# A change to a kernel

A Trainium2 kernel in raw Bass. Each change is traced through the code before it is run; then its result is given, and at the end why.

## The inputs

From the reference program:

~~~python
kernel_name = 'mk_recurrent_d1_jaxref_r2_4894c2'
_drawn_inputs = setup_inputs
def setup_inputs(seed: int=0):
    np.random.seed(seed)
    _w = jnp.asarray
    def _L0_attn_setup():
        import jax, jax.numpy as jnp
        import numpy as np
        LN_EPS = 1e-05
        key = jax.random.key(seed)
        ks = jax.random.split(key, 5)
        B, S, E, H = (4, 512, 512, 16)
        sd = E ** (-0.5)
        return {'x': jax.random.normal(ks[0], (B, S, E), jnp.float32), 'Wq': jax.random.normal(ks[1], (E, E), jnp.float32) * sd, 'Wk': jax.random.normal(ks[2], (E, E), jnp.float32) * sd, 'Wv': jax.random.normal(ks[3], (E, E), jnp.float32) * sd, 'bias_table': jax.random.normal(ks[4], (2 * S - 1, H), jnp.float32) * 0.02, 'ln_gamma': jnp.ones((E,), jnp.float32), 'ln_beta': jnp.zeros((E,), jnp.float32)}
    _L0_attn_in = _L0_attn_setup()
    def _L0_ffn_setup():
        import jax, jax.numpy as jnp
        import numpy as np
        import math
        BETA = 0.9
        THRESHOLD = 1.0
        NUM_STEPS = 5
        ALPHA = 2.0
        @jax.custom_vjp
        def spike_fn(u):
            return (u > 0).astype(u.dtype)
        def _spike_fwd(u):
            return (spike_fn(u), u)
        def _spike_bwd(u, g):
            s = jnp.pi / 2.0 * ALPHA * u
            return (g * (ALPHA / 2.0) / (1.0 + s * s),)
        spike_fn.defvjp(_spike_fwd, _spike_bwd)
        key = jax.random.key(seed)
        k1, k2, k3 = jax.random.split(key, 3)
        n_embd = 512
        x = jax.random.normal(k1, (4, 1024, n_embd), dtype=jnp.float32)
        W_fc = jax.random.normal(k2, (4 * n_embd, n_embd), dtype=jnp.float32) / math.sqrt(n_embd)
        W_proj = jax.random.normal(k3, (n_embd, 4 * n_embd), dtype=jnp.float32) / math.sqrt(4 * n_embd)
        return {'x': x, 'W_fc': W_fc, 'W_proj': W_proj}
    _L0_ffn_in = _L0_ffn_setup()
    _d = {'L0_attn_x': _L0_attn_in['x'], 'L0_attn_Wq': _L0_attn_in['Wq'], 'L0_attn_Wk': _L0_attn_in['Wk'], 'L0_attn_Wv': _L0_attn_in['Wv'], 'L0_attn_bias_table': _L0_attn_in['bias_table'], 'L0_attn_ln_gamma': _L0_attn_in['ln_gamma'], 'L0_attn_ln_beta': _L0_attn_in['ln_beta'], 'L0_ffn_W_fc': _L0_ffn_in['W_fc'], 'L0_ffn_W_proj': _L0_ffn_in['W_proj']}
    _x0 = _d['L0_attn_x']
    _d['L0_attn_x'] = jax.random.normal(jax.random.fold_in(jax.random.key(seed), 1), (8, 1024, 512), dtype=_x0.dtype)
    del _x0
    return _d
def setup_inputs(seed=0):
    import zlib
    import numpy as np
    out = dict(_drawn_inputs(seed))
    spreads = {'L0_attn_ln_gamma': (1.0, 0.2), 'L0_attn_ln_beta': (0.0, 0.1)}
    factors = {'L0_attn_Wq': 6.036, 'L0_attn_Wk': 5.863}
    for name, (base, spread) in spreads.items():
        noise = np.random.default_rng([zlib.crc32(name.encode()), seed]).standard_normal(out[name].shape)
        drawn = base * np.exp(spread * noise) if base else spread * noise
        out[name] = jnp.asarray(drawn.astype(out[name].dtype))
    for name, factor in factors.items():
        out[name] = (out[name] * factor).astype(out[name].dtype)
    return out
~~~

## The kernel

This version passes the check below. Parts that the changes do not touch are left out, as marked.

~~~python
from contextlib import ExitStack
import concourse.bass as bass
from concourse import mybir
ALU = mybir.AluOpType
ACT = mybir.ActivationFunctionType
F32 = mybir.dt.float32
F16 = mybir.dt.float16
BF16 = mybir.dt.bfloat16
I32 = mybir.dt.int32
AX = mybir.AxisListType.X
P = 128
BANK = 512
LN_EPS = 1e-5
STEPS = 5
BETA = 0.9
EXPONENT = 0x7F800000
EXP_LN_SET = 6
# ... lines 18 to 23 stand in the diff
        ins=[], outs=[], act_func_set_id=EXP_LN_SET))
def wait(eng, s, value):
# ... lines 26 to 32 stand in the diff
        sb = lambda name, shape: ctx.enter_context(nc.sbuf_tensor(name, shape, F32))
        self.recurrence_or_probs = sb("recurrence_or_probs", [P, 4, 4, 512])
# ... lines 35 to 42 stand in the diff
        self.sig_done = sem("sig_done")
        self.norm_loaded = sem("norm_loaded")
        self.gate_stored = sem("gate_stored")
# ... lines 46 to 87 stand in the diff
        sb = lambda name, shape, dt: ctx.enter_context(nc.sbuf_tensor(name, shape, dt))
        sem = lambda name: ctx.enter_context(nc.semaphore(name))
        stage_fc = sb("stage_fc", [P, EB, 2048], F32)
        stage_pr = spiking.recurrence_or_probs[:].rearrange("p a b n -> p (a b) n")
        stage_qkv = [spiking.gate_or_tokens[:, 0:4], spiking.gate_or_tokens[:, 4:8], spiking.x_or_gate[:]]
# ... lines 93 to 98 left out
        ps = ctx.enter_context(nc.psum_tensor("ps_norm", [P, 8, BANK], F32))
# ... lines 100 to 129 left out
        def _(sp):
# ... lines 131 to 142 left out
        def _(pool):
            nc.gpsimd.memset(w["ident"][:], 0.0).then_inc(ident_step, 1)
            pool.wait_ge(ident_step, 1)
            nc.gpsimd.affine_select(out=w["ident"][:], in_=w["ident"][:], compare_op=ALU.not_equal, fill=1.0,
                                    base=0, pattern=[[-1, P]], channel_multiplier=1).then_inc(ident_step, 1)
# ... lines 148 to 154 left out
        def _(act):
# ... lines 156 to 160 left out
            def root(which, first, powers):
                act.wait_ge(normed[which], (2, 2, 7)[which])
                last = first + len(powers)
# ... lines 164 to 168 left out
            def hi(which, pieces_of):
# ... lines 170 to 187 left out
        def _(pe):
            def column_sums(n):
                for c in range(4):
                    if n < 4:
                        last = nc.tensor.matmul(ps[:, c, :], ones[:], square[:, n % 2, c * BANK:(c + 1) * BANK],
                                                   start=(n == 0), stop=(n == 3))
                    elif n < 8:
                        last = nc.tensor.matmul(ps[:, 4, :], ones[:], square[:, n % 2, c * BANK:(c + 1) * BANK],
                                                   start=(n == 4 and c == 0), stop=(n == 7 and c == 3))
                    else:
                        last = nc.tensor.matmul(ps[:, n - 3, :], ones[:], square[:, 2 + n % 2, c * BANK:(c + 1) * BANK],
# ... lines 199 to 209 left out
        def _(dve):
# ... lines 211 to 246 left out
            nc.vector.tensor_copy(w["unscale"][:, 1:2], work[:, 10:11]).then_inc(scale_step[QKV], 1)
# ... lines 248 to 260 left out
            nc.vector.scalar_tensor_tensor(w["unscale"][:, 0:1], work[:, 21:22], 1.0 / (16.0 * 256.0), work[:, 9:10],
                                           ALU.mult, ALU.mult).then_inc(scale_step[PROJ], 1)
            lo(7, 11)
def feed_forward(nc, d, w, spiking, NC):
    LAG = 2
    with ExitStack() as ctx:
        sb = lambda name, shape, dt: ctx.enter_context(nc.sbuf_tensor(name, shape, dt))
        pt = lambda name, shape, dt: ctx.enter_context(nc.psum_tensor(name, shape, dt))
        sem = lambda name: ctx.enter_context(nc.semaphore(name))
        ident = w["ident"]
        y_ready, lif, norm_loaded = spiking.y_ready, spiking.lif, spiking.norm_loaded
        x_in = sb("x_in", [P, 4, 512], F32)
        xn = sb("xn", [P, 4, 512], F32)
        xnT = sb("xnT_part", [P, 2, 2, EB, 512], F16)
# ... lines 275 to 279 left out
        hid_part = sb("hid_part", [P, 4, 2, 512], F16)
        y = spiking.y
        ps_y = pt("ps_y", [P, 4, BANK], F32)
        ps_fc = pt("ps_fc", [P, 2, BANK], F32)
# ... lines 284 to 289 stand in the diff
        newton = sem("newton")
        xn_ready = sem("xn_ready")
# ... lines 292 to 294 left out
        xt_stored = sem("xt_stored")
# ... lines 296 to 313 left out
        def _(sp):
            def load_x(c):
                wait(sp, xn_ready, c * 4)
                sp.dma_start(x_in[:], d["x"].rearrange("(c t p) e -> c p t e", p=P, t=4)[c]).then_inc(x_loaded, 16)
            def chunk(c, par, ahead=True):
                sp.wait_ge(xt_hi, c * 4 + 4)
                sp.wait_ge(xt_lo, c * 4 + 4)
                for part in range(2):
                    sp.dma_start(d["xnT"][:, part].rearrange("c (k p) s -> c p k s", p=P)[c],
                                 xnT[:, par, part]).then_inc(xt_stored, 16)
                if ahead:
                    load_x(c + 1)
# ... lines 326 to 333 stand in the diff
                sp.dma_start(dst[:], bass.AP(tensor=d[name].tensor, offset=0, ap=[[0, P], [1, 512]])).then_inc(norm_loaded, 16)
            chunks(sp, chunk, NC - 2)
# ... lines 336 to 341 stand in the diff
                if k == 0:
                    pe.wait_ge(xn_ready, c * 4 + 4)
                n = c * 4 + k
                wait(pe, xt_hi, n - 1)
                wait(pe, xt_lo, n - 1)
                for t in range(4):
                    last = nc.tensor.transpose(ps_t[:, k % 2, t * P:(t + 1) * P], xn[:, t, k * P:(k + 1) * P], ident[:])
                last.then_inc(xt_ps, 1)
            def fc(c, par, f):
# ... lines 351 to 354 left out
                wait(pe, relu_done, n - 1)
                m = 0
                for k in range(EB):
                    for a, b in TERMS:
                        last = nc.tensor.matmul(ps_fc[:, f % 2, :], w["fc"][:, a, k, f * P:(f + 1) * P],
# ... lines 360 to 362 left out
            def proj(c, f):
# ... lines 364 to 366 left out
                for t in range(4):
                    if f == 0:
                        wait(pe, y_ready, (c - 1) * 4 + t + 1)
                    for m, (a, b) in enumerate(TERMS):
                        last = nc.tensor.matmul(ps_y[:, t, :], hid_part[:, f % 4, a, t * P:(t + 1) * P],
# ... lines 372 to 399 left out
        def _(act):
# ... lines 401 to 405 left out
            def part_hi(c, par, k):
# ... lines 407 to 409 left out
                nc.scalar.activation(xnT[:, par, 0, k, :], ps_t[:, k % 2, :], ACT.Copy).then_inc(xt_hi, 1)
            def hid_hi(c, f):
# ... lines 412 to 414 left out
                nc.scalar.activation(hid_part[:, f % 4, 0, :], hid[:, f % 2, :], ACT.Copy).then_inc(hi_done, 1)
            def chunk(c, par, ahead=True):
                first = isinstance(c, int) and c == 0
                for f in range(FB):
# ... lines 419 to 421 left out
                    elif not first:
                        hid_hi(c - 1, FB - 1)
                    if f == 2 and not first:
                        copy_y(c - 1)
# ... lines 426 to 439 stand in the diff
            load_exp_ln_tables(nc, act)
            root(0)
            for k in range(EB):
                part_hi(0, 0, k)
            chunks(act, chunk, NC - 2)
            chunk(NC - 1, (NC - 1) % 2, ahead=False)
            hid_hi(NC - 1, FB - 1)
            copy_y(NC - 1)
        @block.vector
        def _(dve):
            def statistics(c):
                dve.wait_ge(x_loaded, c * 16 + 16)
                for t in range(4):
                    wait(dve, stat_ready, (c - 1) * 9 + t + 5)
                    nc.vector.bn_stats(stats[:, t, :], x_in[:, t, :]).then_inc(stat_ready, 1)
                wait(dve, xn_ready, c * 4)
# ... lines 456 to 480 left out
            def square(c, f):
                n = c * FB + f
                dve.wait_ge(relu_done, n + 1)
                wait(dve, hi_done, n - 1)
                wait(dve, lo_done, n - 1)
                nc.vector.tensor_tensor(hid[:, f % 2, :], relu[:, f % 2, :], relu[:, f % 2, :], ALU.mult).then_inc(sq_done, 1)
            def hid_lo(c, f):
                n = c * FB + f
                dve.wait_ge(hi_done, n + 1)
                nc.vector.tensor_tensor(hid_part[:, f % 4, 1, :], hid[:, f % 2, :], hid_part[:, f % 4, 0, :],
                                        ALU.subtract).then_inc(lo_done, 1)
            def chunk(c, par, ahead=True):
                first = isinstance(c, int) and c == 0
                for f in range(FB):
                    square(c, f)
                    if f:
# ... lines 497 to 506 stand in the diff
                        normalise(c + 1)
                    if ahead and f in (8, 10, 12, 14):
# ... lines 509 to 511 left out
            for k in range(EB):
                part_lo(0, 0, k)
            chunks(dve, chunk, NC - 2)
            chunk(NC - 1, (NC - 1) % 2, ahead=False)
            hid_lo(NC - 1, FB - 1)
HEADS = 16
HD = 32
HG = 4
S = 1024
TB = S // P
SLOT_STEPS = 16
SCALE = 512.0 ** -0.5
TW = S
TABLE_COLS = S - 1 + P
ROWS = 3 * HD
TILE_LAG = 3
WEIGH_LAG = 3
SUBTRACTED = 3
VALUES = {0: (0, 0), 2: (0, 1), 4: (1, 0), 6: (1, 1)}
QUERY_KEYS = {12: (0, 0), 14: (0, 1), 16: (1, 0), 18: (1, 1), 20: (2, 0), 22: (2, 1), 24: (3, 0), 26: (3, 1)}
SUM_VALUES, ROWS_1, ROWS_0, OUT_1, OUT_0 = 8, 10, 27, 28, 30
LAST_OUT_1, LAST_OUT_0, LAST_STATISTICS, LAST_NORMALISE = 20, 23, {24: 0, 25: 1, 26: 2, 27: 3}, {29: 0, 30: 1, 31: 2}
# ... lines 534 to 542 stand in the diff
    NC = 2 * NB
    with ExitStack() as ctx:
        sb = lambda name, shape, dt: ctx.enter_context(nc.sbuf_tensor(name, shape, dt))
        pt = lambda name, shape, dt: ctx.enter_context(nc.psum_tensor(name, shape, dt))
        sem = lambda name: ctx.enter_context(nc.semaphore(name))
        xT = sb("xT", [P, 2, EB, S], F16)
        toep = sb("toep", [P, 2, HG, TW], F32)
        qst = sb("qst", [P, 2, HG, S], F16)
        kst = sb("kst", [P, 2, HG, S], F16)
        nat = sb("nat", [P, 2, 2, S], F16)
        val = sb("val", [P, 2, TB, P], F32)
# ... lines 554 to 568 left out
        gate_t = spiking.x_or_gate
# ... lines 570 to 574 left out
        st_ps = pt("st_ps", [P, 2, BANK], F32)
        acc = pt("acc", [P, BANK], F32)
# ... lines 577 to 582 stand in the diff
        toep_loaded = [sem(f"toep_loaded{i}") for i in range(2)]
        qk_ps = sem("qk_ps")
        qk_hi = sem("qk_hi")
        qk_read = sem("qk_read")
        v_ps = sem("v_ps")
        v_read = sem("v_read")
# ... lines 589 to 594 left out
        rows_read = sem("rows_read")
# ... lines 596 to 604 left out
        tr_read = sem("tr_read")
# ... lines 606 to 626 left out
        class Slot:
# ... lines 628 to 647 left out
            def tile_before(self, k):
                if k:
                    t = self.tiles(k - 1)
                else:
                    fixed = isinstance(self.b, int)
                    t = (self.g, self.par, 2 * (SLOT_STEPS - 1 - TILE_LAG)) if not fixed or 0 <= self.g else None
# ... lines 654 to 657 left out
            return (b, hg - 1) if hg else (b - 1, 3)
        def bias_width(k):
# ... lines 660 to 665 stand in the diff
        @block.sync
        def _(sp):
            tiles = lambda name: d[name].rearrange("(n p) e -> n p e", p=P)
            def load_xT(b):
                for half in range(2):
                    wait(sp, xt_loaded[half], b * 32)
                    for part in range(2):
                        sp.dma_start(xT[:, part, :, half * 512:(half + 1) * 512],
                                     d["xnT"].rearrange("c a (k p) s -> c a p k s", p=P)[b * 2 + half, part]
                                     ).then_inc(xt_loaded[half], 16)
            def load_tile(n):
                wait(sp, fin_step, (n - 3) * 2)
# ... lines 678 to 694 left out
            def load_rows(G, par, half):
                sp.wait_ge(rows_read, G * 2 + half + 1)
                for j in range(HG):
                    sp.dma_start(qst[ROWS:ROWS + SUBTRACTED, par, j, half * 512:(half + 1) * 512],
                                 sub_rows[j * HD:j * HD + SUBTRACTED, half, :]).then_inc(rows_loaded[half], 16)
            def slot(b, hg):
# ... lines 701 to 703 left out
                if s.scores:
                    wait(sp, st_done, g * 64)
                    sp.wait_ge(qk_read, g * 4 + 8)
                    for j in range(HG):
                        rows = slice(j * HD, (j + 1) * HD)
                        for dst, at, src, part in ((qst, 0, 0, 0), (kst, 0, 1, 0), (qst, 1, 0, 0),
                                                   (kst, 1, 1, 1), (qst, 2, 0, 1), (kst, 2, 1, 0)):
                            sp.dma_start(dst[at * HD:(at + 1) * HD, op, j, :], nat[rows, src, part, :]).then_inc(stacked[j], 16)
                if s.new_batch and s.scores:
                    load_toep(s)
                    wait(sp, v_ps, g * 2 + 4)
# ... lines 715 to 721 stand in the diff
                    sp.wait_ge(spiking.gate_stored, NC * 16)
                    for n in range(4):
                        load_tile(n)
                if s.main:
# ... lines 726 to 733 left out
            for j in range(HG):
                known = d["tableT"].shape[1]
                sp.dma_start(far[j * HD:(j + 1) * HD, :], bass.AP(tensor=d["tableT"].tensor, offset=j * known + known - 1,
                                                                 ap=[[0, HD], [HG * known, HG]]),
# ... lines 738 to 742 left out
                store_last(t)
            for i in range(3):
# ... lines 745 to 781 stand in the diff
                for t in range(TB - 1):
                    last = nc.tensor.matmul(misc[:, :TB], val[:, s.par, t, :], before_key[:, t, :],
                                            start=(t == 0), stop=(t == TB - 2))
                last.then_inc(pre_ps, 1)
                last_use[0] = (pre_read, s.g + 1)
            def rows(G, half):
                take_misc()
                pe.wait_ge(sub_step, (G * 2 + half) * 6 + 6)
                for q in range(4):
                    last = nc.tensor.matmul(misc[:, q * P:(q + 1) * P], subT[:, half, q].rearrange("p j r -> p (j r)"),
                                            identh[:], start=True, stop=True)
                last.then_inc(rows_ps, 1)
                last_use[0] = (rows_read, G * 2 + half + 1)
            def transpose_out(g, half):
                take_misc()
                pe.wait_ge(acc_read, g * 2 + half + 1)
                for q in range(4):
                    last = nc.tensor.transpose(misc[:, q * P:(q + 1) * P], outT[:, half, q * P:(q + 1) * P], w["ident"][:])
                last.then_inc(tr_ps, 1)
                last_use[0] = (tr_read, g * 2 + half + 1)
            def score_tile(G, par, i):
# ... lines 803 to 807 left out
                for c in range(2):
                    last = nc.tensor.matmul(s_ps[:, i % 2, c * 512:(c + 1) * 512], qst[0:ROWS, par, j, st * P:(st + 1) * P],
# ... lines 810 to 819 left out
            def weigh(b, hg, k):
# ... lines 821 to 829 left out
                for j in range(HG):
                    last = nc.tensor.matmul(acc[j * HD:(j + 1) * HD, :], val[:, par, tb, j * HD:(j + 1) * HD],
                                            prob[:, k % PROBS, j, :], start=(tb == 0), stop=(tb == 7))
                last.then_inc(pv_done, 1)
            def between(s, h):
# ... lines 835 to 840 left out
                if h == ROWS_1 and s.main:
                    rows(s.g, 1)
                if h in QUERY_KEYS and s.project:
                    project_qk(s, *QUERY_KEYS[h])
                if h == ROWS_0 and s.scores:
                    rows(s.g + 1, 0)
                if h == s.out_0 and s.main:
# ... lines 848 to 854 stand in the diff
                    if s.main:
                        score_t(s, k, 2 * second)
# ... lines 857 to 859 left out
                    if second and (s.main if k >= WEIGH_LAG else s.prev):
                        weigh(*last_weighed(b, hg, h))
                    between(s, h)
            pe.wait_ge(consts, CONSTS)
# ... lines 864 to 868 left out
        def _(act):
            def exp_t(s, k, j):
                n = s.g * 64 + k * 4 + j
                act.wait_ge(st_done, n + 1)
                wait(act, pv_done, s.g * SLOT_STEPS + k - PROBS + 1)
                nc.scalar.activation(prob[:, k % PROBS, j, :], st_ps[:, j % 2, :], ACT.Exp).then_inc(p_done, 1)
            def exp_sum(G, par, i):
# ... lines 876 to 878 left out
                nc.scalar.activation(s_sb[:, i % 4, :], s_sb[:, i % 4, :], ACT.Exp, bias=nmax[:, par, j, st:st + 1], scale=-1.0,
                                     accum_out=den[:, par, j, st:st + 1]).then_inc(sum_done, 1)
            def ln_sums(G, par, half):
                act.wait_ge(sum_done, G * 32 + half * 16 + 16)
                nc.scalar.activation(lnd[:, half], den[:, par, :, half * 4:half * 4 + 4], ACT.Ln).then_inc(ln_done, 1)
            def root(F):
                half = F % 2
                act.wait_ge(fin_stat, F * 9 + 9)
# ... lines 887 to 904 stand in the diff
                        ln_sums(s.g + 1, 1 - s.par, 0)
                    if s.main:
# ... lines 907 to 909 left out
                        exp_sum(*s.tiles(k))
                    if k == 4 and s.finish and s.step == 0:
# ... lines 912 to 920 stand in the diff
        def _(dve):
            def row_max(G, par, i):
# ... lines 923 to 925 left out
                wait(dve, sum_done, n - 3)
                nc.vector.tensor_scalar(s_sb[:, i % 4, :], s_ps[:, i % 2, :], -1.0, None, ALU.mult, ALU.min,
                                        accum_out=nmax[:, par, j, st:st + 1]).then_inc(max_done, 1)
            def take_v(s, c):
                dve.wait_ge(v_ps, s.g * 2 + 2 + c + 1)
                wait(dve, pv_done, s.g * SLOT_STEPS - 4 * (1 - c))
                nc.vector.tensor_scalar(val[:, 1 - s.par, c * 4:c * 4 + 4, :].rearrange("p a n -> p (a n)"), misc[:],
                                        w["unscale"][:, 1:2], None, ALU.mult).then_inc(v_read, 1)
            def take_values(s):
                dve.wait_ge(pre_ps, s.g + 1)
                nc.vector.tensor_scalar(prefix[:, s.par, :], misc[:, :TB], far[:, s.hg:s.hg + 1], None,
                                        ALU.mult).then_inc(pre_read, 1)
            def copy_acc(g, par, half):
                dve.wait_ge(pv_done, g * 16 + half * 8 + 8)
                dve.wait_ge(pre_read, g + 1)
                wait(dve, tr_ps, g * 2 + half - 1)
                nc.vector.tensor_tensor(outT[:, half, :].rearrange("p (q n) -> p q n", q=4),
                                        acc[:].rearrange("p (q n) -> p q n", q=4),
                                        prefix[:, par, half * 4:half * 4 + 4].unsqueeze(2).broadcast_to([P, 4, P]),
                                        ALU.add).then_inc(acc_read, 1)
            def take_qk(g, u):
                n = g * 4 + 8 + u
                which, c = u // 2, u % 2
                factor = SCALE if which == 0 else 1.0
                hi = nat[:, which, 0, c * 512:(c + 1) * 512]
# ... lines 951 to 960 stand in the diff
                wait(dve, rows_loaded[half], G * 64)
                nc.vector.tensor_copy(sub_rows[:, half, :], misc[:]).then_inc(rows_read, 1)
            def take_out(b, hg, half):
                g = b * HG + hg
                dve.wait_ge(tr_ps, g * 2 + half + 1)
                if isinstance(g, int) and g == 0 and half == 0:
                    dve.wait_ge(spiking.gate_stored, NC * 16)
                if hg == 0:
                    wait(dve, out_stored[(b * 2 + half) % 3], (b * 2 + half) // 3 * 64)
                at = (b * 2 + half) % 3 * 4
                nc.vector.tensor_copy(tok[:, at:at + 4, hg * P:(hg + 1) * P],
                                      misc[:].rearrange("p (q e) -> p q e", q=4)).then_inc(tr_read, 1)
# ... lines 973 to 1007 left out
            def finish_last(t):
                F, n = 2 * NB - 1, 8 * NB - 4 + t
                row = tok[:, F % 3 * 4 + t, :]
                nc.vector.scalar_tensor_tensor(row, row, fmv[:, F % 2, t, 0:1], spiking.gamma[:],
                                               ALU.subtract, ALU.mult).then_inc(last_step, 1)
                dve.wait_ge(last_step, t * 4 + 1)
                nc.vector.scalar_tensor_tensor(row, row, frs[:, F % 2, 6, t:t + 1], spiking.beta[:],
                                               ALU.mult, ALU.add).then_inc(last_step, 1)
                dve.wait_ge(last_step, t * 4 + 2)
                dve.wait_ge(fin_loaded[n % 4], (n // 4 + 1) * 32)
                nc.vector.tensor_tensor(row, row, gate_t[:, n % 4, :], ALU.mult).then_inc(last_step, 1)
                dve.wait_ge(last_step, t * 4 + 3)
                nc.vector.tensor_tensor(row, row, x_t[:, n % 4, :], ALU.add).then_inc(last_step, 1)
# ... lines 1021 to 1027 stand in the diff
                if h == ROWS_1 and s.main:
                    take_rows(s.g, 1)
                if h in QUERY_KEYS and QUERY_KEYS[h][1] and s.project:
                    take_qk(s.g, QUERY_KEYS[h][0])
                if h == ROWS_0 and s.scores:
                    take_rows(s.g + 1, 0)
                if h == s.out_0 and s.main:
                    take_out(b, hg, 0)
            def slot(b, hg):
                s = Slot(b, hg)
                for h in range(2 * SLOT_STEPS):
                    k, second = h // 2, h % 2
                    tiles = s.tiles(k)
                    if h == 2 * WEIGH_LAG and s.prev:
# ... lines 1042 to 1050 stand in the diff
                    if s.finish and s.step == 0 and h in STATISTICS:
                        finish_statistics(s.done, STATISTICS[h])
                    if s.finish and h in NORMALISE[s.step]:
                        finish_normalise(s.done, NORMALISE[s.step][h])
                    if s.last and h in LAST_STATISTICS:
                        finish_statistics(NB * 2 - 2, LAST_STATISTICS[h])
                    if s.last and h in LAST_NORMALISE:
                        finish_normalise(NB * 2 - 2, LAST_NORMALISE[h])
# ... lines 1059 to 1071 stand in the diff
            finish_normalise(NB * 2 - 2, 3)
            for t in range(4):
# ... lines 1074 to 1078 left out
        def _(pool):
            def gated(F, t):
# ... lines 1081 to 1084 left out
                nc.gpsimd.tensor_tensor(row, row, gate_t[:, n % 4, :], ALU.mult).then_inc(fin_step, 1)
# ... lines 1086 to 1097 left out
            def subtracted(G, par, half):
                n = G * 2 + half
                base = n * 6
# ... lines 1101 to 1106 left out
                for r in range(2):
# ... lines 1108 to 1110 left out
                    nc.gpsimd.tensor_tensor(sub[:, r + 1], sub[:, r], columns(r), ALU.subtract).then_inc(sub_step, 1)
                pool.wait_ge(sub_step, base + 5)
                nc.gpsimd.tensor_tensor(columns(2), sub[:, 2], unit[:], ALU.mult).then_inc(sub_step, 1)
            def slot(b, hg):
                s = Slot(b, hg)
                for k in range(SLOT_STEPS):
                    if s.main and k >= 1:
                        add_bias(b, hg, k - 1)
                    elif s.prev and k == 0:
                        add_bias(*before(b, hg), SLOT_STEPS - 1)
                    if k == 3 and s.main:
                        subtracted(s.g, s.par, 1)
                    if k == 11 and s.scores:
                        subtracted(s.g + 1, 1 - s.par, 0)
                    if s.finish:
# ... lines 1126 to 1131 stand in the diff
            add_bias(NB - 1, HG - 1, SLOT_STEPS - 1)
            for t in range(4):
                gated(2 * NB - 2, t)
def attention_gated_by_spikes(nc, x, fcT, prT, qT, kT, vT, tableT, gamma, beta, out):
    tokens = x.shape[0]
    xnT = nc.dram_tensor("xnT", [tokens // 512, 2, EB * P, 512], F16).ap()
    gate = nc.dram_tensor("gate", [tokens, EB * P], F32).ap()
# ... lines 1139 to 1142 left out
    with ExitStack() as ctx:
        sb = lambda name, shape, dt: ctx.enter_context(nc.sbuf_tensor(name, shape, dt))
        w = {m: sb(f"w_{m}", [P, 2, EB, 512], F16) for m in "qkv"}
        w["unscale"] = sb("unscale", [P, 4], F32)
        w["ident"] = sb("ident", [P, P], F32)
        spiking = SpikingGate(nc, ctx, d)
        with ExitStack() as first:
            w["fc"] = first.enter_context(nc.sbuf_tensor("w_fc", [P, 2, EB, 2048], F16))
# ... lines 1151 to 1154 left out
def kernel(**inputs):
# ... lines 1156 to 1172 left out
    for name, a in laid_out.items():
        a = _np.ascontiguousarray(a)
        arrays[name] = a
        args.append(nc.dram_tensor(name, a.shape, _mybir.dt.from_np(a.dtype), kind="ExternalInput").ap())
    tokens, width = laid_out["in_x"].shape
    args.append(nc.dram_tensor("result", (tokens, width), _mybir.dt.float32, kind="ExternalOutput").ap())
# ... lines 1179 to 1181 left out
~~~

## The check

Each version is built for the chip and then run in the instruction-level simulator with its race detector on. The run must end, and the outputs must be finite and agree with the reference within bounds. A version can fail by a data race, a semaphore race, a deadlock, NaN or inf, wrong values, a read of memory that it has not written, or a refusal by the build. The simulator fills memory that was never written with NaN and refuses most reads of bytes that still belong to an earlier tile. The race detector takes semaphore waits and drains, with what follows from them, as order. Queue order serves between TensorE's matmuls and transposes, except in the row-tile case below; on another engine it does not order a compute instruction's write after an earlier compute instruction's read, whatever the distance. It also counts as data races, when nothing orders them, two engines on one PSUM bank and 32-partition quadrant, reads included; two matmuls from different row tiles of one tiling mode into one bank and quadrant; and two Pool instructions in which different Q7 cores both read or both write the same 16 partitions, the cores being counted from each operand's start partition. A wait on an engine's compute instruction covers its earlier compute instructions. Most reads of SBUF or PSUM bytes last written under another tensor's name are refused, padding included.

## Change 1, to the kernel above

~~~diff
--- before.py
+++ after.py
@@ -18,6 +18,21 @@
 EB = 4
 FB = 16
 TERMS = ((0, 0), (0, 1), (1, 0))
+def spike_thresholds():
+    def spikes(y):
+        mem, count = 0.0, 0
+        for _ in range(STEPS):
+            mem = BETA * mem + y - (1.0 if mem > 1.0 else 0.0)
+            count += mem > 1.0
+        return count
+    found = []
+    for n in range(1, STEPS + 1):
+        low, high = 0.0, 2.0
+        for _ in range(80):
+            middle = (low + high) / 2
+            low, high = (low, middle) if spikes(middle) >= n else (middle, high)
+        found.append(high)
+    return found
 def load_exp_ln_tables(nc, act):
     act.add_instruction(mybir.InstLoadActFuncSet(
         name=nc.get_next_instruction_name(), engine=mybir.EngineType.Activation,
@@ -26,7 +41,7 @@
     if not (isinstance(value, int) and value <= 0):
         eng.wait_ge(s, value)
 class SpikingGate:
-    STEPS = 14
+    STEPS = STEPS + 1
     def __init__(self, nc, ctx, d):
         self.nc, self.d = nc, d
         sem = lambda name: ctx.enter_context(nc.semaphore(name))
@@ -35,8 +50,11 @@
         self.gate_or_tokens = sb("gate_or_tokens", [P, 12, 512])
         self.x_or_gate = sb("x_or_gate", [P, 4, 512])
         gamma, beta = sb("gamma_row", [P, 512]), sb("beta_row", [P, 512])
-        self.y, self.neg_mem, self.leak, self.spikes = (self.recurrence_or_probs[:, i] for i in range(4))
+        self.y, self.spikes, self.sigmoids = (self.recurrence_or_probs[:, i] for i in range(3))
+        self.thresholds = spike_thresholds()
         self.gate = self.gate_or_tokens[:, 0:4]
+        self.xT_first = self.gate_or_tokens[:, 4:12].rearrange("p a n -> p (a n)").bitcast(F16).rearrange(
+            "p (a k s) -> p a k s", a=2, k=EB)
         self.gamma, self.beta = gamma, beta
         self.y_ready = sem("y_ready")
         self.lif = sem("lif")
@@ -46,42 +64,31 @@
     def store(self, eng, c):
         eng.wait_ge(self.lif, c * self.STEPS + self.STEPS)
         eng.dma_start(self.d["gate"].rearrange("(c t p) e -> c p t e", p=P, t=4)[c], self.gate).then_inc(self.gate_stored, 16)
-    def recurrence(self, c, i):
+    def count_spikes(self, c, i):
         dve = self.nc.vector
-        base = c * self.STEPS
+        wait(dve, self.lif, c * self.STEPS + i)
         if i == 0:
             dve.wait_ge(self.y_ready, c * 4 + 4)
-        wait(dve, self.lif, base + i)
-        if i == 0:
-            op = self.nc.vector.scalar_tensor_tensor(self.leak, self.y, BETA, self.y, ALU.mult, ALU.add)
-        elif i == 1:
-            op = self.nc.vector.scalar_tensor_tensor(self.neg_mem, self.y, 1.0, self.leak, ALU.is_gt, ALU.subtract)
-        elif i == 2:
-            op = self.nc.vector.tensor_scalar(self.spikes, self.y, 1.0, None, ALU.is_gt)
-        elif i < 13:
-            kind = (i - 3) % 3
-            if kind == 0:
-                op = self.nc.vector.scalar_tensor_tensor(self.spikes, self.neg_mem, -1.0, self.spikes, ALU.is_lt, ALU.add)
-            elif kind == 1:
-                op = self.nc.vector.scalar_tensor_tensor(self.leak, self.neg_mem, -BETA, self.y, ALU.mult, ALU.add)
-            else:
-                op = self.nc.vector.scalar_tensor_tensor(self.neg_mem, self.neg_mem, -1.0, self.leak, ALU.is_lt, ALU.subtract)
+            op = self.nc.vector.tensor_scalar(self.spikes, self.y, self.thresholds[0], None, ALU.is_gt)
         else:
-            dve.wait_ge(self.sig_done, c * 3 + 3)
-            wait(dve, self.gate_stored, c * 16)
-            op = self.nc.vector.scalar_tensor_tensor(self.gate, self.spikes, 1.0 / STEPS, self.leak, ALU.mult, ALU.mult)
+            op = self.nc.vector.scalar_tensor_tensor(self.spikes, self.y, self.thresholds[i], self.spikes, ALU.is_gt, ALU.add)
         op.then_inc(self.lif, 1)
+    def gate_chunk(self, c):
+        dve = self.nc.vector
+        dve.wait_ge(self.sig_done, c * 3 + 3)
+        wait(dve, self.gate_stored, c * 16)
+        self.nc.vector.scalar_tensor_tensor(self.gate, self.spikes, 1.0 / STEPS, self.sigmoids, ALU.mult, ALU.mult).then_inc(self.lif, 1)
     def sigmoid(self, c, i):
         act = self.nc.scalar
         if i == 0:
-            act.wait_ge(self.lif, c * self.STEPS + 13)
-            op = self.nc.scalar.activation(self.leak, self.spikes, ACT.Exp, scale=-1.0 / STEPS)
+            act.wait_ge(self.lif, c * self.STEPS + STEPS)
+            op = self.nc.scalar.activation(self.sigmoids, self.spikes, ACT.Exp, scale=-1.0 / STEPS)
         else:
             act.wait_ge(self.sig_done, c * 3 + i)
             if i == 1:
-                op = self.nc.scalar.activation(self.leak, self.leak, ACT.Ln, bias=1.0)
+                op = self.nc.scalar.activation(self.sigmoids, self.sigmoids, ACT.Ln, bias=1.0)
             else:
-                op = self.nc.scalar.activation(self.leak, self.leak, ACT.Exp, scale=-1.0)
+                op = self.nc.scalar.activation(self.sigmoids, self.sigmoids, ACT.Exp, scale=-1.0)
         op.then_inc(self.sig_done, 1)
 def prepare_weights(nc, d, w, spiking):
     with ExitStack() as ctx:
@@ -284,6 +291,7 @@
         ps_t = pt("ps_t", [P, 2, BANK], F32)
         x_loaded = sem("x_loaded")
         rows_stored = sem("rows_stored")
+        first_loaded = sem("first_loaded")
         stat_ready = sem("stat_ready")
         var_logged = sem("var_logged")
         rstd_guess = sem("rstd_guess")
@@ -326,8 +334,14 @@
                 of_chunk = lambda t: t.rearrange("(c h) p n -> c h p n", h=heads)[c]
                 ext = d["table_ext"].unsqueeze(1).broadcast_to(d["table_rows"].shape)
                 sp.dma_start(of_chunk(d["table_rows"]), of_chunk(ext)).then_inc(rows_stored, 16)
-                if not (isinstance(c, int) and c < 2):
-                    spiking.store(sp, c - 2)
+                if c == 4:
+                    sp.wait_ge(xt_stored, 64)
+                    for half in range(2):
+                        for part in range(2):
+                            sp.dma_start(spiking.xT_first[:, part, :, half * 512:(half + 1) * 512],
+                                         d["xnT"].rearrange("c a (k p) s -> c a p k s", p=P)[half, part]).then_inc(first_loaded, 16)
+                if c >= 1:
+                    spiking.store(sp, c - 1)
             heads = d["table_ext"].shape[0] // NC
             load_x(0)
             for dst, name in ((spiking.gamma, "gamma"), (spiking.beta, "beta")):
@@ -336,6 +350,7 @@
             chunk(NC - 1, (NC - 1) % 2, ahead=False)
             sp.wait_ge(xt_stored, 32 * NC)
             sp.wait_ge(rows_stored, 16 * NC)
+            sp.wait_ge(first_loaded, 64)
         @block.tensor
         def _(pe):
             def transpose(c, k):
@@ -426,14 +441,14 @@
                     act.wait_ge(fc_done, n + 1)
                     wait(act, sq_done, n - 1)
                     nc.scalar.activation(relu[:, f % 2, :], ps_fc[:, f % 2, :], ACT.Relu).then_inc(relu_done, 1)
-                    if f < 3 and not (isinstance(c, int) and c < 2):
-                        spiking.sigmoid(c - 2, f)
+                    if 8 <= f < 11 and not first:
+                        spiking.sigmoid(c - 1, f - 8)
                     if ahead and f == 2:
                         root(c + 1)
                     if ahead and f in (7, 9, 11, 13):
                         part_hi(c + 1, 1 - par, (f - 7) // 2)
             def copy_y(c):
-                wait(act, lif, (c - 1) * spiking.STEPS + 11)
+                wait(act, lif, (c - 1) * spiking.STEPS + STEPS)
                 for t in range(4):
                     act.wait_ge(y_ps, c * 4 + t + 1)
                     nc.scalar.activation(y[:, t, :], ps_y[:, t, :], ACT.Copy, scale=w["unscale"][:, 0:1]).then_inc(y_ready, 1)
@@ -497,10 +512,10 @@
                         hid_lo(c, f - 1)
                     elif not first:
                         hid_lo(c - 1, FB - 1)
-                    if f == 3 and not (isinstance(c, int) and c < 2):
-                        spiking.recurrence(c - 2, 13)
-                    if f >= 3 and not first:
-                        spiking.recurrence(c - 1, f - 3)
+                    if 3 <= f < 3 + STEPS and not first:
+                        spiking.count_spikes(c - 1, f - 3)
+                    if f == 13 and not first:
+                        spiking.gate_chunk(c - 1)
                     if ahead and f == 1:
                         statistics(c + 1)
                     if ahead and f == 4:
@@ -534,9 +549,8 @@
 STATISTICS = {0: 0, 1: 1, 2: 2, 3: 3}
 NORMALISE = ({19: 0, 21: 1}, {19: 2, 21: 3})
 GATED = ({11: (0,), 12: (1,)}, {11: (2,), 12: (3,)})
-CONSTS = 4 + TB - 1
-RECURRENCES = {(-2, 17): (0, 1), (-2, 19): (2, 3), (-2, 23): (4, 5), (-2, 27): (6, 7), (-2, 31): (8,),
-               (-1, 0): (9,), (-1, 2): (10,), (-1, 4): (11,), (-1, 5): (12,), (-1, 12): (13,)}
+CONSTS = 3 + TB - 1
+LAST_SPIKES = {(-2, 3): 0, (-2, 9): 1, (-2, 15): 2, (-2, 19): 3, (-2, 23): 4}
 PROBS = 4
 def attention(nc, d, w, spiking, NB):
     NG = 4 * NB
@@ -577,6 +591,7 @@
         misc = pt("misc", [P, BANK], F32)
         consts = sem("consts")
         unit_set = sem("unit_set")
+        kst_ones = sem("kst_ones")
         const_loaded = sem("const_loaded")
         xt_loaded = [sem(f"xt_loaded{i}") for i in range(2)]
         stacked = [sem(f"stacked{j}") for j in range(HG)]
@@ -660,6 +675,8 @@
             return min(512, (k % 8 + 1) * P - k // 8 * 512)
         def add_count(g, k):
             return g * 12 + (k + 1 if k < 8 else k - 3)
+        def prelude_bank(n):
+            return (st_ps[:, 1, :], 1, spiking.xT_first) if n % 2 else (misc, 0, spiking.xT_first)
         def last_weighed(b, hg, h):
             k = h // 2 - WEIGH_LAG
             return (b, hg, k) if k >= 0 else (*before(b, hg), SLOT_STEPS + k)
@@ -715,7 +732,6 @@
                     load_xT(b + 1)
                 elif s.new_batch:
                     load_xT(b + 1)
-                    spiking.store(sp, NC - 2)
                 elif s.scores:
                     load_toep(s)
                 if s.finish and s.done == 0 and s.step == 0:
@@ -745,37 +761,41 @@
                 sp.wait_ge(out_stored[i], len(range(i, 2 * NB, 3)) * 64)
         @block.tensor
         def _(pe):
-            last_use = [None]
-            def take_misc():
-                if last_use[0]:
-                    pe.wait_ge(*last_use[0])
+            last_use = [None, None]
+            def take_misc(spare=0):
+                if last_use[spare]:
+                    pe.wait_ge(*last_use[spare])
             def project_v(s, c, part):
+                bank, spare, x = prelude_bank(c) if s.g < 0 else (misc, 0, xT)
                 if part == 0:
-                    take_misc()
+                    take_misc(spare)
+                    if s.g == 0:
+                        pe.wait_ge(xt_loaded[c], 32)
                 terms = [(q, k, a, bb) for q in range(4) for k in range(EB) for a, bb in TERMS]
                 for n in range(part * 24, part * 24 + 24):
                     q, k, a, bb = terms[n]
                     t = c * 4 + q
-                    last = nc.tensor.matmul(misc[:, q * P:(q + 1) * P], xT[:, a, k, t * P:(t + 1) * P],
+                    last = nc.tensor.matmul(bank[:, q * P:(q + 1) * P], x[:, a, k, t * P:(t + 1) * P],
                                             w["v"][:, bb, k, s.next_hg * P:(s.next_hg + 1) * P],
                                             start=(n % 12 == 0), stop=(n % 12 == 11))
                 if part == 1:
                     last.then_inc(v_ps, 1)
-                    last_use[0] = (v_read, s.g * 2 + 2 + c + 1)
+                    last_use[spare] = (v_read, s.g * 2 + 2 + c + 1)
             def project_qk(s, u, part):
+                bank, spare, x = prelude_bank(u) if s.g < 0 else (misc, 0, xT)
                 if part == 0:
-                    take_misc()
-                    if u < 2 and s.ahead_hg == 0:
+                    take_misc(spare)
+                    if u < 2 and s.ahead_hg == 0 and s.main:
                         pe.wait_ge(xt_loaded[u], (s.b + 2) * 32)
                 ww, c = w["q" if u < 2 else "k"], u % 2
                 terms = [(k, a, bb) for k in range(EB) for a, bb in TERMS]
                 for n in range(part * 6, part * 6 + 6):
                     k, a, bb = terms[n]
-                    last = nc.tensor.matmul(misc[:], ww[:, a, k, s.ahead_hg * P:(s.ahead_hg + 1) * P],
-                                            xT[:, bb, k, c * 512:(c + 1) * 512], start=(n == 0), stop=(n == 11))
+                    last = nc.tensor.matmul(bank[:], ww[:, a, k, s.ahead_hg * P:(s.ahead_hg + 1) * P],
+                                            x[:, bb, k, c * 512:(c + 1) * 512], start=(n == 0), stop=(n == 11))
                 if part == 1:
                     last.then_inc(qk_ps, 1)
-                    last_use[0] = (qk_read, s.g * 4 + 8 + u + 1)
+                    last_use[spare] = (qk_read, s.g * 4 + 8 + u + 1)
             def sum_values(s):
                 take_misc()
                 pe.wait_ge(v_read, s.g * 2 + 2)
@@ -848,7 +868,9 @@
                     transpose_out(s.g, 0)
             def slot(b, hg):
                 s = Slot(b, hg)
-                last_use[0] = ((tr_read, s.g * 2 - 1) if s.prev else (rows_read, 1) if s.main else (qk_read, 4) if s.scores else None)
+                if s.g == 0:
+                    pe.wait_ge(kst_ones, 1)
+                    pe.wait_ge(qk_read, 8)
                 for h in range(2 * SLOT_STEPS):
                     k, second = h // 2, h % 2
                     tiles = s.tiles(k)
@@ -887,18 +909,35 @@
                 nc.scalar.activation(frs[:, half, 1, :], frs[:, half, 0, :], ACT.Ln).then_inc(fin_log, 1)
                 act.wait_ge(fin_log, F + 1)
                 nc.scalar.activation(frs[:, half, 2, :], frs[:, half, 1, :], ACT.Exp, scale=-0.5).then_inc(fin_guess, 1)
+            def prelude_takes(s, h):
+                if h in QUERY_KEYS and QUERY_KEYS[h][1]:
+                    u = QUERY_KEYS[h][0]
+                    n, which, c = s.g * 4 + 8 + u, u // 2, u % 2
+                    if u == 0:
+                        for j in range(HG):
+                            wait(act, stacked[j], s.g * 96 + 192)
+                    act.wait_ge(qk_ps, n + 1)
+                    nc.scalar.activation(nat[:, which, 0, c * 512:(c + 1) * 512], prelude_bank(u)[0][:], ACT.Copy,
+                                         scale=SCALE if which == 0 else 1.0).then_inc(qk_hi, 1)
+                if h in VALUES and VALUES[h][1] and s.scores:
+                    c = VALUES[h][0]
+                    act.wait_ge(v_ps, s.g * 2 + 2 + c + 1)
+                    nc.scalar.activation(val[:, 1 - s.par, c * 4:c * 4 + 4, :].rearrange("p a n -> p (a n)"), prelude_bank(c)[0][:],
+                                         ACT.Copy, scale=w["unscale"][:, 1:2]).then_inc(v_read, 1)
             def slot(b, hg):
                 s = Slot(b, hg)
                 if isinstance(s.g, int) and s.g == 0:
                     act.wait_ge(spiking.lif, NC * spiking.STEPS)
                 for k in range(SLOT_STEPS):
-                    if isinstance(s.g, int) and s.g == -1 and 3 <= k < 6:
-                        spiking.sigmoid(NC - 1, k - 3)
                     if s.main:
                         exp_t(s, k, 0)
                         exp_t(s, k, 1)
                     if s.tile_before(k):
                         exp_sum(*s.tile_before(k))
+                    if s.g < 0:
+                        prelude_takes(s, 2 * k)
+                    if s.g == -2 and k >= SLOT_STEPS - 3:
+                        spiking.sigmoid(NC - 1, k - SLOT_STEPS + 3)
                     if k == 3 and s.main:
                         ln_sums(s.g, s.par, 1)
                     if k == 11 and s.scores:
@@ -912,9 +951,6 @@
                         root(s.done)
                     if k == 14 and s.last:
                         root(NB * 2 - 2)
-            load_exp_ln_tables(nc, act)
-            for i in range(3):
-                spiking.sigmoid(NC - 2, i)
             slots(act, slot)
             root(NB * 2 - 1)
         @block.vector
@@ -951,10 +987,12 @@
                 if u == 0:
                     for j in range(HG):
                         wait(dve, stacked[j], g * 96 + 192)
-                dve.wait_ge(qk_ps, n + 1)
-                nc.vector.tensor_scalar(hi, misc[:], factor, None, ALU.mult).then_inc(qk_hi, 1)
+                bank = prelude_bank(u)[0] if g < 0 else misc
+                if g >= 0:
+                    dve.wait_ge(qk_ps, n + 1)
+                    nc.vector.tensor_scalar(hi, bank[:], factor, None, ALU.mult).then_inc(qk_hi, 1)
                 dve.wait_ge(qk_hi, n + 1)
-                nc.vector.scalar_tensor_tensor(nat[:, which, 1, c * 512:(c + 1) * 512], misc[:], factor, hi,
+                nc.vector.scalar_tensor_tensor(nat[:, which, 1, c * 512:(c + 1) * 512], bank[:], factor, hi,
                                                ALU.mult, ALU.subtract).then_inc(qk_read, 1)
             def take_rows(G, half):
                 dve.wait_ge(rows_ps, G * 2 + half + 1)
@@ -1021,7 +1059,7 @@
             def take_misc(b, hg, s, h):
                 if h == SUM_VALUES and s.main:
                     take_values(s)
-                if h in VALUES and VALUES[h][1] and s.scores:
+                if h in VALUES and VALUES[h][1] and s.scores and s.main:
                     take_v(s, VALUES[h][0])
                 if h == s.out_1 and s.prev:
                     take_out(*before(b, hg), 1)
@@ -1042,9 +1080,10 @@
                         copy_acc(s.g - 1, 1 - s.par, 1)
                     if h == 2 * WEIGH_LAG + 16 and s.main:
                         copy_acc(s.g, s.par, 0)
-                    if isinstance(s.g, int) and s.g < 0 and (s.g, h) in RECURRENCES:
-                        for i in RECURRENCES[s.g, h]:
-                            spiking.recurrence(NC - 1, i)
+                    if (s.g, h) in LAST_SPIKES:
+                        spiking.count_spikes(NC - 1, LAST_SPIKES[s.g, h])
+                    if (s.g, h) == (-1, 15):
+                        spiking.gate_chunk(NC - 1)
                     if tiles:
                         row_max(tiles[0], tiles[1], tiles[2] + second)
                     take_misc(b, hg, s, h)
@@ -1059,13 +1098,11 @@
             nc.vector.memset(subT[:], 0.0).then_inc(consts, 1)
             nc.vector.memset(before_key[:], 0.0).then_inc(consts, 1)
             nc.vector.tensor_copy(identh[:], w["ident"][:]).then_inc(consts, 1)
-            nc.vector.memset(kst[ROWS:ROWS + SUBTRACTED], 1.0).then_inc(consts, 1)
-            dve.wait_ge(consts, 4)
+            dve.wait_ge(consts, 3)
             for t in range(TB - 1):
                 nc.vector.memset(before_key[:, t, t + 1:], 1.0).then_inc(consts, 1)
             dve.wait_ge(const_loaded, 64)
             dve.wait_ge(spiking.norm_loaded, 32)
-            spiking.recurrence(NC - 2, 13)
             slots(dve, slot)
             copy_acc(NG - 1, (NG - 1) % 2, 1)
             take_out(NB - 1, HG - 1, 1)
@@ -1126,6 +1163,7 @@
                         for t in GATED[s.step].get(k, ()):
                             gated(s.done, t)
             nc.gpsimd.memset(unit[:], 1.0).then_inc(unit_set, 1)
+            nc.gpsimd.memset(kst[ROWS:ROWS + SUBTRACTED], 1.0).then_inc(kst_ones, 1)
             pool.wait_ge(unit_set, 1)
             pool.wait_ge(consts, 1)
             slots(pool, slot)
~~~

### Trace

1. The hunks, in order.
- `spike_thresholds`: host bisection, five floats.
- `SpikingGate.STEPS` goes from 14 to 6. `sigmoids` is slot 2 of `recurrence_or_probs`. `xT_first` is an F16 view of `gate_or_tokens[:, 4:12]`.
- `recurrence` becomes `count_spikes` and `gate_chunk`. `sigmoid` waits on `lif` at c*6+5.
- feed_forward SP: `first_loaded`, four DMAs into `xT_first` at c == 4 after `xt_stored` 64, `store(c-1)`, and a final wait for 64.
- feed_forward ACT and DVE: the spiking work moves to chunk c-1, and `copy_y` waits on `lif` (c-1)*6+5.
- attention: `CONSTS` 10, `LAST_SPIKES`, `kst_ones`, `prelude_bank`; `store(NC-2)` removed.
- PE: two `last_use` entries, prelude banks `misc` and `st_ps[:, 1]`, per-slot reset of `last_use` removed, new waits at g == 0.
- ACT: `prelude_takes`, last sigmoid moved, table load removed.
- DVE: prelude hi and `take_v` dropped, `kst` memset moved to Pool.

2. Thresholds. After the first spike the membrane is 0.9·mem + y − reset. With y > 1 every step spikes: mem2 = 1.9y − 1 > 1 needs y > 1.0526. At y = 1.01 the membranes are 1.01, 0.919, 1.837, 1.663, 1.507, which gives 4 spikes. At y = 0.99 they are 0.99, 1.88, 1.68, 1.50, 1.34, also 4. At y = 0.7 they are 0.7, 1.33, 0.897, 1.507, 1.06, giving 3. At y = 0.5 they are 0.5, 0.95, 1.355, 0.72, 1.148, giving 2. The count rises with y at these points, so the sum of five `is_gt` results matches except within rounding of a threshold.

3. `lif` counts. Each chunk has five `count_spikes` increments and one from `gate_chunk`, 6 in all, all from DVE. `count_spikes(c, 0)` waits for c*6, the gate of c-1, which waited on `sig_done`. So `spikes` is rewritten after both its readers. `copy_y(c)` waits for (c-1)*6+5, the last read of `y`. `sigmoid(c, 0)` waits for c*6+5, which covers the earlier gate's read of `sigmoids`. `gate_chunk` has no `lif` wait, but `sig_done` c*3+3 follows from c*6+5. It waits on `gate_stored` c*16. Store c-1 is issued in SP chunk c after `lif` c*6 (DVE chunk c, f = 13), and gate(c) comes in DVE chunk c+1. Store c-1 therefore sits ahead of any need for it, and no cycle forms.

4. `xT_first` shape: 8 × 512 fp32 = 16384 bytes = 8192 F16 = 2 × 4 × 1024. It is disjoint from `gate` (columns 0:4) and keeps the tensor name. Its earlier use is `stage_qkv`, finished in `prepare_weights`.

5. The wait before the four loads is `sp.wait_ge(xt_stored, 64)` at c == 4. `xt_stored` is one semaphore, incremented by `then_inc(xt_stored, 16)` for two DMAs per chunk. Just before this wait, SP issues the two stores of chunk 4, so ten DMAs have been issued, for a final total of 160. The loads read `d["xnT"]` chunks 0 and 1, which the first four DMAs write. Is 64 reached only by those four? The Trainium skill, "DMA: Bandwidth & Descriptors", states that completion is not FIFO per issuing engine. It also states that a count on a shared semaphore can be filled by a later DMA's early engines. The value 64 identifies chunks 0 and 1 only if SP already knows, through another wait, that they have landed.

6. Search for such knowledge. `xnT[:, par, part]` is double-buffered, so `part_hi(c)` and `part_lo(c)` must wait until the store of chunk c-2 has read it. Those waits (lines 407 to 409 and the `part_lo` body) are left out. SP at chunk 4 has waited for `xt_hi` and `xt_lo` 20, which follow the part copies of chunk 4. In the passing version those copies are ordered after the store of chunk 2, and the only semaphore on those stores is `xt_stored`.

7. What value could that wait use? `part_hi(c+1)` runs during chunk c. The stores of chunk c+1 wait on it. The stores of chunk c are issued after `xt_hi` c*4+4, independently of that wait. An unambiguous total for `part_hi(4)` is 128, the stores of chunks 0 to 3 with none of chunk 4 issued. The passing version has no semaphore race. The printed structure thus makes a full-count wait of at least 64 before `xt_hi` 20 likely. SP's wait for 64 is then already implied, and the DRAM writes of chunks 0 and 1 are ordered before the loads. The suspicion is weakened but not shown closed: the wait value lies inside a stretch of in-flight increments only if that chain fails.

8. `c == 4` and `c >= 1` need an integer c, and `chunks` is left out. `RECURRENCES[s.g, h]` was guarded by `isinstance`, while `(b * 2 + half) % 3` used as a list index in `take_out` shows integer b. For c the same is likely but not printed.

9. Prelude banks, g = -2. For u = 0 to 3 the banks alternate `misc`, `st_ps[:, 1]`. ACT reads the bank after `qk_ps` n+1. DVE reads it after `qk_hi` n+1, so the two readers are ordered. PE reuses a bank after `qk_read` through `last_use[spare]`: u = 2 waits for 1, u = 3 for 2. At g = -1, `project_v` c = 0 waits on `qk_read` 3 and c = 1 on 4. u = 0 waits on `v_read` 1 and u = 1 on `v_read` 2. ACT alone raises `v_read` to 2, and DVE continues from g = 0.

10. `nat` rewrite at g = -1: ACT waits on `stacked[j]` 96, the full six DMAs. SP issues those after `qk_read` g*4+8 = 4, which DVE reaches in slot -2 provided its spike counts proceed. They need `y_ready` and the earlier `lif` counts. The sigmoids at k = 13 to 15 wait on `lif` from h = 23, ahead of DVE's take at h = 26. That take needs ACT's `prelude_takes(s, 26)` at k = 13, which precedes the sigmoid. No cycle.

11. g = 0: `pe.wait_ge(qk_read, 8)` frees `st_ps[:, 1]` before `score_t`. `kst_ones` orders the Pool memset of partitions 96 to 98 before the first transposed scores. The prelude's `score_tile` reads `0:ROWS` only. `project_v` waits on `xt_loaded[c]` 32. `rows(0, 0)` at h = 27 sets `last_use[0]`, and the carried entry equals the removed reset value. The first `take_out` overwrites `tok` at columns 0:4 after `gate_stored` NC*16. Columns 4:12 are written later, after `tr_ps` increments that follow all PE reads of `xT_first`. `CONSTS` = 3 + 7 = 10 matches the increments.

12. Weighing. No fault is certain on the printed lines. The riskiest new access is the DRAM read behind `sp.wait_ge(xt_stored, 64)`. It is closed through `sp.wait_ge(xt_hi, c * 4 + 4)` and the buffer-reuse wait that precedes it. A semaphore race there is the remaining possibility. The forecast is a pass.

Verdict before the run: it passes the check (chance of passing: 62 in 100).

### Result

The version failed with a data race.

~~~text
RaceCondition: Serialization hazard (Pool instruction with Q7 core 6 writing SBUF partitions 96-111 then Pool instruction with Q7 core 0 writing SBUF partitions 96-111): the earlier instruction is Pool instruction #11 and engine Pool is only synchronized with Pool instructions through #10 when the current instruction issues; two Q7 cores both reading, or both writing, the same 16 SBUF partitions at the same time can corrupt data and hang the Pool engine (seen on trn2 hardware). Make the Pool engine wait for the earlier instruction's completion before it issues the current one.
Earlier instruction:
I-43607 :  PL Memset out=[dt.float32@unit_set:[[16, 128], [1, 16]]] mode=Const constant=1065353216  update:S[unit_set]++1
Current instruction:
I-43608 :  PL Memset out=[dt.float16@kst_set+786432:[[8192, 3], [1, 8192]]] mode=Const constant=15360  update:S[kst_ones]++1
~~~

## Trying a fix

The message names two Pool memsets. The earlier, instruction #11, fills `unit` with 1.0 on 128 partitions, so Q7 core 6 writes partitions 96-111. The current one fills `kst[ROWS:ROWS + SUBTRACTED]`; `ROWS` is 3 * 32 = 96, and cores are counted from that start, so core 0 writes partitions 96-98, in the same group of 16. The change moved this memset from DVE to Pool and put it before `pool.wait_ge(unit_set, 1)`, so Pool is synchronised only through #10. A repair can wait for `unit_set` 1 before the memset. The same slip lies on its other side: nothing waits for `kst_ones` on Pool before `slots(pool, slot)`, whose full-height instructions let core 6 write partitions 96-111. A wait for `kst_ones` 1 after it closes that too, and keeps the memset on Pool.

~~~diff
--- before.py
+++ after.py
@@ -1164,6 +1164,7 @@
                             gated(s.done, t)
             nc.gpsimd.memset(unit[:], 1.0).then_inc(unit_set, 1)
+            pool.wait_ge(unit_set, 1)
             nc.gpsimd.memset(kst[ROWS:ROWS + SUBTRACTED], 1.0).then_inc(kst_ones, 1)
-            pool.wait_ge(unit_set, 1)
+            pool.wait_ge(kst_ones, 1)
             pool.wait_ge(consts, 1)
             slots(pool, slot)
~~~

Each Pool memset now completes before the next Pool instruction issues, so the two core numberings never overlap. Both awaited increments come from Pool instructions already issued, so neither wait can deadlock, and no count or space changes. The remaining risk is a second fault that this one hid later in the attention block, in the prelude banks, the moved last gate or left-out lines. The printed waits there look complete, which makes a pass more likely than not. Chance of passing: 70 in 100.

The patched version passed the check.

The pass confirms that `pool.wait_ge(unit_set, 1)` between the two fills closes the reported race; the patched version was not run on a chip. The patch cures the fault and gives up only the overlap of Pool work around the `kst` fill. No run tested the patch without `pool.wait_ge(kst_ones, 1)`. Later full-height Pool work is printed, as in `gated` with `gate_t[:, n % 4, :]`, but whether another wait already orders the `kst` fill before it rests on left-out lines. Returning the fill to DVE would also do, but takes back that move.

## Why change 1 failed

The rule comes from the check: in two unordered Pool instructions, different Q7 cores may not both read or both write the same 16 partitions, the cores being counted from each operand's start partition. The tensors may differ; the shared partition group decides.

In the passing kernel the `kst` fill ran on DVE, and `pool.wait_ge(unit_set, 1)` directly followed the `unit` fill.

The message reports corruption and hangs seen on trn2. The Trainium skill, "GPSIMD Engine Reference", confirms that consecutive Pool instructions are no barrier between cores.

The trace in hindsight. Step 11 visited the new instruction only from its consumer's side: "`kst_ones` orders the Pool memset of partitions 96 to 98 before the first transposed scores." It never looked at the fill's neighbours on Pool. The last hunk prints both fills ahead of `pool.wait_ge(unit_set, 1)`, and the check's text names the hazard. The shape of `unit` is left out, but a fill likely starting at partition 0 next to one starting at 96 would have raised the question.

Step 12 therefore ranked the wrong access as riskiest: `sp.wait_ge(xt_stored, 64)` stands unchanged in the patched version, which passed. The counts in steps 3 and 4 and `CONSTS` = 10 recount correctly. Step 2's clause "With y > 1 every step spikes" is false, as its own y = 1.01 with 4 spikes shows; the failure does not rest on it.

To carry over. When an instruction is added or moved to Pool, compare the start partition and range of each operand with those of every Pool instruction, before or after it, that no wait or drain yet orders against it, even on other tensors. If both instructions read or both write one 16-partition group, and the start partitions give that group to different cores, check that an explicit Pool drain stands between them or that the earlier one's completion is awaited, directly or through a chain of waits, before the later one issues.
